# A change to a kernel

A Trainium2 kernel in raw Bass. Each change is traced through the code before it is run; then its result is given, and at the end why.

## The inputs

The reference program's inputs, by name, type and shape:

~~~text
x: float32 [32, 112, 256]
ctx_1024: float32 [32, 375, 256]
L0_attn_Wq: float32 [256, 256]
L0_attn_bq: float32 [256]
L0_attn_Wk: float32 [256, 256]
L0_attn_bk: float32 [256]
L0_attn_Wv: float32 [256, 256]
L0_attn_bv: float32 [256]
L0_attn_Wo: float32 [256, 256]
L0_attn_bo: float32 [256]
L0_xattn_Wq: float32 [256, 256]
L0_xattn_bq: float32 [256]
L0_xattn_Wk: float32 [256, 256]
L0_xattn_bk: float32 [256]
L0_xattn_Wv: float32 [256, 256]
L0_xattn_bv: float32 [256]
L0_xattn_Wo: float32 [256, 256]
L0_xattn_bo: float32 [256]
L0_ffn_w_gate: float32 [768, 256]
L0_ffn_w_up: float32 [768, 256]
L0_ffn_w_down: float32 [256, 768]
~~~

## The kernel

This version passes the check below. Parts that the changes do not touch are left out, as marked.

~~~python
from contextlib import ExitStack
import numpy as np
import concourse.bass as bass
from concourse import mybir
F32 = mybir.dt.float32
F32R = mybir.dt.float32r
BF16 = mybir.dt.bfloat16
I16 = mybir.dt.int16
U16 = mybir.dt.uint16
ALU = mybir.AluOpType
ACT = mybir.ActivationFunctionType
AX = mybir.AxisListType
B, L, S, D = 32, 112, 375, 256
H, HD = 16, 16
P = 128
KT = D // P
OCT, QUAD = 8, 4
NC = 3
C = S // NC
SP = S + 1
NU = KT * NC
QW = QUAD * L
HALF_ROWS = QUAD * HD
BANK = 512
SCALE = HD ** -0.5
EPS = 1e-5
F = 768
FT = F // P
GT = 4 * L
NG = B * L // GT
QBLK = 32
QMAX = 2.0 ** 15 - 1.0
WMAX = 2.0 ** 3 - 1.0
TINY = 1e-12
SIGQ = 65536.0
LOW = 15
HIGH = -16
STAGES = 7
FIRST = 1 - STAGES
LOOP_FROM = 2
LOOP_PAIRS = (B - STAGES - LOOP_FROM) // 2
LOOP_TO = LOOP_FROM + 2 * LOOP_PAIRS
WORK_USES = (
# ... lines 44 to 48 left out
SLOT_USES = (
# ... lines 50 to 52 left out
WORK_OF = {use: bank for bank, uses in enumerate(WORK_USES) for use, _ in uses}
SLOT_OF = {unit: slot for slot, uses in enumerate(SLOT_USES) for unit, _ in uses}
def before(uses, use, batch):
    place = [u for u, _ in uses].index(use)
    i = batch - uses[place][1]
    while i >= FIRST:
        for name, stage in reversed(uses[:place]):
            if 0 <= i + stage < B:
                yield name, i + stage
        place, i = len(uses), i - 1
class Batch:
    def __init__(self, pair, off):
        self.pair, self.off = pair, off
        self.par = off % 2
        self.looped = not isinstance(pair, int)
    def plus(self, d):
        return Batch(self.pair, self.off + d)
    def back(self, d):
        return Batch(self.pair, self.off - d)
    def exists(self):
        return self.looped or 0 <= self.off < B
# ... lines 74 to 80 left out
        return sum(1 for _ in before(WORK_USES[WORK_OF[use]], use, self.off))
# ... lines 82 to 86 left out
        last = sum(1 for _ in before(uses, use, self.off + 2 * (LOOP_PAIRS - 1)))
# ... lines 88 to 92 left out
def wait(eng, sem, value):
    if isinstance(value, int) and value <= 0:
        return
    eng.wait_ge(sem, value)
def decoder(nc, a, out, x2_dram):
    with ExitStack() as persist:
        def keep(name, shape, dt=F32):
            return persist.enter_context(nc.sbuf_tensor(name, shape, dt))
        ident = keep("ident", [P, P])
        x2T_all = keep("x2T_all", [P, KT, B * L])
        xmax_all = keep("xmax_all", [P, B])
        wT = {n: [keep(f"{n}T_{p}", [P, KT, F], F32R) for p in ("hi", "lo")] for n in ("w_up", "w_gate")}
        w_down = keep("w_down", [P, KT, F])
# ... lines 106 to 110 left out
class AttentionConstants:
    def __init__(self, ctx, nc, a, x2T_all):
        def sb(name, shape, dt=F32):
            return ctx.enter_context(nc.sbuf_tensor(name, shape, dt))
        self.a = a
        self.const_ld = ctx.enter_context(nc.semaphore("const_ld"))
        self.cleared = ctx.enter_context(nc.semaphore("alibi_cleared"))
# ... lines 118 to 134 left out
        N_CONST = len(names) + len(columns) + len(rows) + 7
# ... lines 136 to 152 left out
        for dst, src in ((self.mask8, "mask8"), (self.even_odd, "even_odd"), (self.sel_raw, "sel")):
# ... lines 154 to 164 left out
def quantise_weights(nc, a, ident, wT, w_down, constants):
    NB = KT * F // QBLK
    with ExitStack() as ctx:
        def sb(name, shape, dt=F32):
            return ctx.enter_context(nc.sbuf_tensor(name, shape, dt))
        def sem(name):
            return ctx.enter_context(nc.semaphore(name))
# ... lines 172 to 176 left out
        scale = {n: sb(f"scale_{n}", [P, NB]) for n in order}
        inverse = {n: sb(f"inverse_{n}", [P, NB]) for n in order}
        bank = [ctx.enter_context(nc.psum_tensor(f"wbank{p}", [P, BANK], F32)) for p in range(2)]
        HALF = F // 2
        N_FILLS = 2 * KT
        loaded = {n: sem(f"loaded_{n}") for n in order}
        ident_ld, step_done, value_done = sem("ident_ld"), sem("step_done"), sem("value_done")
        turned, hi_done, lo_done = sem("turned"), sem("hi_done"), sem("lo_done")
        block = ctx.enter_context(nc.Block())
        @block.sync
        def _(sp):
            for n in load_order:
                sp.dma_start(raw[n][:].rearrange("p (t b) e -> p t (b e)", t=a[n].shape[0] // P),
                             a[n].rearrange("(t p) i -> p t i", p=P)).then_inc(loaded[n], 16)
            sp.dma_start(ident[:], a["ident"]).then_inc(ident_ld, 16)
            constants.load_weights(sp, constants.names)
# ... lines 193 to 223 left out
        def _(pool):
            constants.clear_alibi(pool)
        @block.scalar
        def _(act):
            constants.load_columns(act)
            constants.load_rows(act)
            constants.load_alibi(act)
            for f in range(2 * N_FILLS):
                n, k, h = order[f // N_FILLS], (f // 2) % KT, f % 2
                act.wait_ge(turned, f + 1)
                act.activation(wT[n][0][:, k, h * HALF:(h + 1) * HALF], bank[f % 2][:, 0:HALF], ACT.Copy)\
                    .then_inc(hi_done, 1)
        @block.tensor
        def _(pe):
            pe.wait_ge(ident_ld, 16)
            for f in range(2 * N_FILLS):
                e, k, h = f // N_FILLS, (f // 2) % KT, f % 2
                pe.wait_ge(value_done, (1, 3)[e])
                if f >= 2:
                    pe.wait_ge(lo_done, f - 1)
                rows = value[order[e]][:].rearrange("p (t b) e -> p t (b e)", t=FT)
                for j in range(FT // 2):
                    ins = pe.transpose(bank[f % 2][:, j * P:(j + 1) * P],
                                       rows[:, h * (FT // 2) + j, k * P:(k + 1) * P], ident[:])
                ins.then_inc(turned, 1)
def attention(nc, a, ident, x2T_all, xmax_all, x2_dram, constants):
    with ExitStack() as ctx:
        def sb(name, shape, dt=F32):
            return ctx.enter_context(nc.sbuf_tensor(name, shape, dt))
        def sem(name):
            return ctx.enter_context(nc.semaphore(name))
# ... lines 255 to 257 left out
        half = sb("half", [P, 1])
# ... lines 259 to 300 left out
        score = [ctx.enter_context(nc.psum_tensor(f"score{p}", [P, 2, BANK], F32)) for p in range(2)]
        work = [ctx.enter_context(nc.psum_tensor(f"work{p}", [P, BANK], F32)) for p in range(2)]
        outX = ctx.enter_context(nc.psum_tensor("outX", [P, KT, 2 * L], F32))
        maxT = ctx.enter_context(nc.psum_tensor("maxT", [P, BANK], F32))
# ... lines 305 to 346 left out
        block = ctx.enter_context(nc.Block())
# ... lines 348 to 362 left out
            def step(n0, n1, n2, n3, n4, n5, n6):
                if n5:
                    load_x(n5)
                    load_ctx(n5)
                if n0:
                    save_x2(n0)
# ... lines 369 to 409 left out
            def step(n0, n1, n2, n3, n4, n5, n6):
                if n5:
                    add_output_bias(n5)
                if n4:
                    diagonal_queries(n4, 0)
                if n2:
                    inverse_root(n2, 1)
                if n6:
                    diagonal_keys(n6, 0)
                    diagonal_keys(n6, 1)
                if n4:
                    diagonal_queries(n4, 1)
                if n5:
                    inverse_root(n5, 0)
                    add_output_bias_2(n5)
# ... lines 425 to 687 left out
            def largest(n):
                dve.wait_ge(x2_done, n.times(1, 1))
                dve.tensor_reduce(xmax_all[0:L, bass.ds(n.times(1), 1)], x2[:], AX.X, ALU.max,
                                  apply_absolute_value=True).then_inc(xmax_done, 1)
# ... lines 692 to 1024 left out
def feed_forward(nc, out, x2_dram, ident, x2T_all, xmax_all, wT, w_down):
    with ExitStack() as keep:
        def sb(name, shape, dt=F32):
            return keep.enter_context(nc.sbuf_tensor(name, shape, dt))
        U = sb("U", [P, NG, FT, GT])
        up_q = sb("up_q", [P, NG, FT, GT], I16)
        tiny = {n: sb(n, [P, 1]) for n in (
            "x_scale", "x_inv", "up_scale", "up_inv", "gate_scale", "gate_inv",
            "glu_unit", "glu_scale", "glu_inv", "h_unit", "h_scale", "h_inv")}
        ones = sb("ones", [P, P])
        wd = [t[:].rearrange("p k n -> p (k n)").rearrange("p (m n) -> p m n", m=FT) for t in wT["w_gate"]]
        with ExitStack() as parts:
            xh = [[parts.enter_context(nc.sbuf_tensor(f"xq{q}_{p}", [P, KT, GT], F32R)) for p in ("hi", "lo")]
                  for q in range(2)]
            gate_product(nc, x2T_all, xmax_all, wT["w_gate"], ident, ones, U, xh, tiny)
            gated(nc, x2T_all, wT["w_up"], w_down, wd, ident, ones, U, up_q, xh, tiny)
            hidden_values(nc, x2T_all, wT["w_up"], w_down, ident, ones, U, up_q, xh, tiny)
        down(nc, out, x2_dram, x2T_all, wT["w_up"], wd, U, up_q, tiny)
class GlobalMax:
    def __init__(self, ctx, nc, name, ones, ident, bank):
        self.ones, self.ident, self.bank = ones, ident, bank
        self.diag = ctx.enter_context(nc.sbuf_tensor(f"{name}_diag", [P, P], F32))
        self.col = ctx.enter_context(nc.sbuf_tensor(f"{name}_col", [P, 1], F32))
        self.top = ctx.enter_context(nc.sbuf_tensor(f"{name}_top", [P, 1], F32))
        self.col_done = ctx.enter_context(nc.semaphore(f"{name}_col_done"))
        self.diag_done = ctx.enter_context(nc.semaphore(f"{name}_diag_done"))
        self.spread = ctx.enter_context(nc.semaphore(f"{name}_spread"))
        self.top_done = ctx.enter_context(nc.semaphore(f"{name}_top_done"))
    def vector(self, dve, maxima):
        self.spread_out(dve, maxima)
        self.gather(dve)
    def spread_out(self, dve, maxima):
        dve.tensor_reduce(self.col[:], maxima, AX.X, ALU.max).then_inc(self.col_done, 1)
        dve.wait_ge(self.col_done, 1)
        dve.tensor_scalar(self.diag[:], self.ident[:], self.col[:, 0:1], None, ALU.mult).then_inc(self.diag_done, 1)
    def gather(self, dve):
        dve.wait_ge(self.spread, 1)
        dve.tensor_reduce(self.top[:], self.bank, AX.X, ALU.max).then_inc(self.top_done, 1)
        dve.wait_ge(self.top_done, 1)
    def tensor(self, pe):
        pe.wait_ge(self.diag_done, 1)
        pe.matmul(self.bank, self.ones[:], self.diag[:], start=True, stop=True).then_inc(self.spread, 1)
HG = FT // 2
NH = 2 * NG
def xpart(x2T_all, g, part_):
    return x2T_all[:].bitcast(I16)[:, :, bass.ds(g * (2 * GT) + part_ * GT, GT)]
def half_of(t, g, h):
    return t[:, bass.ds(g, 1), h * HG:(h + 1) * HG, :].rearrange("p o m t -> p (o m) t")
def over_groups(eng, step):
    for g in range(2):
        step(g, g, False)
    with eng.Fori(1, NG // 2 - 1) as r:
        for p in range(2):
            step(r * 2 + p, p, False)
    for g in (NG - 2, NG - 1):
        step(g, g % 2, g == NG - 1)
def float_parts(act, x2T_all, xh, g, p, product, x_parts):
    wait(act, product, g * 2 - 2)
    act.activation(xh[p][0][:], xpart(x2T_all, g, 0), ACT.Copy)
    act.activation(xh[p][1][:], xpart(x2T_all, g, 1), ACT.Copy).then_inc(x_parts, 1)
def products(pe, w, xh, bank, g, p, x_parts, product, freed):
    pe.wait_ge(x_parts, g + 1)
    for h in range(2):
        wait(pe, freed, g * 2 + (h - 1))
        for m in range(h * HG, (h + 1) * HG):
            for k in range(KT):
                lhs = [x[:, k, m * P:(m + 1) * P] for x in w]
                rhs = [x[:, k, :] for x in xh[p]]
                dst = bank[h][:, m % HG, 0:GT]
                pe.matmul(dst, lhs[0], rhs[0], start=(k == 0), stop=False)
                pe.matmul(dst, lhs[0], rhs[1], start=False, stop=False)
                ins = pe.matmul(dst, lhs[1], rhs[0], start=False, stop=(k == KT - 1))
        ins.then_inc(product, 1)
class Steps:
    def __init__(self, dve, sem):
        self.dve, self.sem, self.count = dve, sem, 0
    def done(self, ins):
        self.count += 1
        ins.then_inc(self.sem, 1)
        self.dve.wait_ge(self.sem, self.count)
    def quantiser(self, top, unit, scale, inv):
        self.done(self.dve.tensor_scalar(scale[:], top[:], unit[:, 0:1], None, ALU.mult))
        self.done(self.dve.tensor_scalar(scale[:], scale[:], 1.0 / QMAX, TINY, ALU.mult, ALU.max))
        self.done(self.dve.reciprocal(inv[:], scale[:]))
        self.done(self.dve.tensor_scalar(inv[:], inv[:], unit[:, 0:1], None, ALU.mult))
def gate_product(nc, x2T_all, xmax_all, w_gate, ident, ones, U, xh, tiny):
    with ExitStack() as ctx:
        def sem(name):
            return ctx.enter_context(nc.semaphore(name))
        xq = ctx.enter_context(nc.sbuf_tensor("xq", [P, KT, GT], I16))
        maxima = ctx.enter_context(nc.sbuf_tensor("gate_maxima", [P, NG], F32))
        bank = [ctx.enter_context(nc.psum_tensor(f"gbank{h}", [P, HG, BANK], F32)) for h in range(2)]
        spread = [ctx.enter_context(nc.psum_tensor(f"gspread{p}", [P, BANK], F32)) for p in range(2)]
        ones_done, steps, xq_done, xpart_done = (sem(f"g{n}") for n in ("ones_done", "steps", "xq_done", "xpart_done"))
        x_parts, product, stored, maxed = (sem(f"g{n}") for n in ("x_parts", "product", "stored", "maxed"))
        top = [GlobalMax(ctx, nc, n, ones, ident, spread[k][:, 0:P]) for k, n in enumerate(("x_top", "gate_top"))]
        block = ctx.enter_context(nc.Block())
        @block.gpsimd
        def _(pool):
            pool.memset(ones[:], 1.0).then_inc(ones_done, 1)
        @block.scalar
        def _(act):
            def parts(g, p):
                act.wait_ge(xpart_done, g + 1)
                float_parts(act, x2T_all, xh, g, p, product, x_parts)
            def step(g, p, last):
                if not last:
                    parts(g + 1, 1 - p)
                for h in range(2):
                    act.wait_ge(product, g * 2 + (h + 1))
                    act.activation(half_of(U, g, h), bank[h][:, :, 0:GT], ACT.Copy).then_inc(stored, 1)
            parts(0, 0)
            over_groups(act, step)
        @block.vector
        def _(dve):
            def quantise_x(g):
                wait(dve, xpart_done, g)
                dve.tensor_scalar(xq[:], x2T_all[:, :, bass.ds(g * GT, GT)], tiny["x_inv"][:, 0:1], None,
                                  ALU.mult).then_inc(xq_done, 1)
                dve.wait_ge(xq_done, g + 1)
                dve.tensor_scalar(xpart(x2T_all, g, 0), xq[:], HIGH, None, ALU.bitwise_and)
                dve.tensor_scalar(xpart(x2T_all, g, 1), xq[:], LOW, None, ALU.bitwise_and).then_inc(xpart_done, 1)
            def step(g, p, last):
                if not last:
                    quantise_x(g + 1)
                dve.wait_ge(stored, g * 2 + 2)
                dve.tensor_reduce(maxima[:, bass.ds(g, 1)], U[:, bass.ds(g, 1)], AX.XYZ, ALU.max,
                                  apply_absolute_value=True).then_inc(maxed, 1)
            top[0].vector(dve, xmax_all[:])
            small = Steps(dve, steps)
            small.done(dve.tensor_scalar(tiny["x_scale"][:], top[0].top[:], 1.0 / QMAX, TINY, ALU.mult, ALU.max))
            small.done(dve.reciprocal(tiny["x_inv"][:], tiny["x_scale"][:]))
            quantise_x(0)
            over_groups(dve, step)
            dve.wait_ge(maxed, NG)
            top[1].vector(dve, maxima[:])
            small.quantiser(top[1].top, tiny["x_scale"], tiny["gate_scale"], tiny["gate_inv"])
        @block.tensor
        def _(pe):
            pe.wait_ge(ones_done, 1)
            top[0].tensor(pe)
            over_groups(pe, lambda g, p, last: products(pe, w_gate, xh, bank, g, p, x_parts, product, stored))
            top[1].tensor(pe)
def gated(nc, x2T_all, w_up, w_down, wd, ident, ones, U, up_q, xh, tiny):
    with ExitStack() as ctx:
        def sem(name):
            return ctx.enter_context(nc.semaphore(name))
        room = up_q[:].rearrange("p g m t -> p (g m t)")
        N = HG * GT
        sig = [room[:, 2 * k * N:2 * (k + 1) * N].bitcast(F32).rearrange("p (m t) -> p m t", m=HG) for k in range(2)]
        gate_q = [room[:, (4 + k) * N:(5 + k) * N].rearrange("p (m t) -> p m t", m=HG) for k in range(2)]
        sig_q = [room[:, (6 + k) * N:(7 + k) * N].bitcast(U16).rearrange("p (m t) -> p m t", m=HG) for k in range(2)]
        maxima = {n: ctx.enter_context(nc.sbuf_tensor(f"{n}_maxima", [P, NH], F32)) for n in ("up", "glu")}
        bank = [ctx.enter_context(nc.psum_tensor(f"ubank{h}", [P, HG, BANK], F32)) for h in range(2)]
        spare = [ctx.enter_context(nc.psum_tensor(f"uspare{p}", [P, BANK], F32)) for p in range(2)]
        turned, hi_done, lo_done, steps = (sem(f"u{n}") for n in ("turned", "hi_done", "lo_done", "steps"))
        x_parts, product, up_maxed = (sem(f"u{n}") for n in ("x_parts", "product", "maxed"))
        gate_q_done, sig_done, sig_q_done = sem("gate_q_done"), sem("sig_done"), sem("sig_q_done")
        glu_done, glu_maxed = sem("glu_done"), sem("glu_maxed")
        top = {n: GlobalMax(ctx, nc, f"{n}_top", ones, ident, spare[k][:, 0:P]) for k, n in enumerate(("up", "glu"))}
        N_FILLS = 2 * KT
        block = ctx.enter_context(nc.Block())
        def down_part(half, f):
            return wd[half][:, (f % 2) * HG:(f % 2 + 1) * HG, (f // 2) * P:(f // 2 + 1) * P]
        @block.scalar
        def _(act):
            for f in range(N_FILLS):
                act.wait_ge(turned, f + 1)
                act.activation(down_part(0, f), spare[f % 2][:, 0:HG * P].rearrange("p (m n) -> p m n", m=HG),
                               ACT.Copy).then_inc(hi_done, 1)
            def sigmoid(g, h):
                wait(act, glu_done, g * 2 + (h - 1))
                act.activation(gate_q[h], half_of(U, g, h), ACT.Copy, scale=tiny["gate_inv"][:, 0:1])\
                    .then_inc(gate_q_done, 1)
                act.wait_ge(gate_q_done, g * 2 + (h + 1))
                act.activation(sig[h], gate_q[h], ACT.Sigmoid, scale=tiny["gate_scale"][:, 0:1]).then_inc(sig_done, 1)
                act.wait_ge(sig_done, g * 2 + (h + 1))
                act.activation(sig_q[h], sig[h], ACT.Copy, scale=SIGQ).then_inc(sig_q_done, 1)
            def step(g, p, last):
                if not last:
                    float_parts(act, x2T_all, xh, g + 1, 1 - p, product, x_parts)
                sigmoid(g, 0)
                sigmoid(g, 1)
            float_parts(act, x2T_all, xh, 0, 0, product, x_parts)
            over_groups(act, step)
        @block.vector
        def _(dve):
            for f in range(N_FILLS):
                dve.wait_ge(hi_done, f + 1)
                dve.tensor_tensor(down_part(1, f), spare[f % 2][:, 0:HG * P].rearrange("p (m n) -> p m n", m=HG),
                                  down_part(0, f).bitcast(F32), ALU.subtract).then_inc(lo_done, 1)
            def largest_up(g, h):
                dve.wait_ge(product, g * 2 + (h + 1))
                dve.tensor_reduce(maxima["up"][:, bass.ds(g * 2 + h, 1)], bank[h][:, :, 0:GT], AX.XY, ALU.max,
                                  apply_absolute_value=True).then_inc(up_maxed, 1)
            def glu(g, h):
                dve.wait_ge(sig_q_done, g * 2 + (h + 1))
                dve.tensor_tensor(half_of(U, g, h), gate_q[h], sig_q[h], ALU.mult).then_inc(glu_done, 1)
            def largest_glu(g, h):
                dve.wait_ge(glu_done, g * 2 + (h + 1))
                dve.tensor_reduce(maxima["glu"][:, bass.ds(g * 2 + h, 1)], half_of(U, g, h), AX.XY, ALU.max,
                                  apply_absolute_value=True).then_inc(glu_maxed, 1)
            def step(g, p, last):
                for h in range(2):
                    largest_up(g, h)
                    glu(g, h)
                    if h:
                        largest_glu(g, 0)
                    elif not isinstance(g, int) or g > 0:
                        largest_glu(g - 1, 1)
            over_groups(dve, step)
            dve.wait_ge(up_maxed, NH)
            top["up"].spread_out(dve, maxima["up"][:])
            largest_glu(NG - 1, 1)
            dve.wait_ge(glu_maxed, NH)
            top["glu"].spread_out(dve, maxima["glu"][:])
            top["up"].gather(dve)
            small = Steps(dve, steps)
            small.quantiser(top["up"].top, tiny["x_scale"], tiny["up_scale"], tiny["up_inv"])
            top["glu"].gather(dve)
            small.done(dve.tensor_scalar(tiny["glu_unit"][:], tiny["gate_scale"][:], 1.0 / SIGQ, None, ALU.mult))
            small.quantiser(top["glu"].top, tiny["glu_unit"], tiny["glu_scale"], tiny["glu_inv"])
        @block.tensor
        def _(pe):
            for f in range(N_FILLS):
                if f >= 2:
                    pe.wait_ge(lo_done, f - 1)
                for j in range(HG):
                    m = (f % 2) * HG + j
                    ins = pe.transpose(spare[f % 2][:, j * P:(j + 1) * P], w_down[:, f // 2, m * P:(m + 1) * P], ident[:])
                ins.then_inc(turned, 1)
            over_groups(pe, lambda g, p, last: products(pe, w_up, xh, bank, g, p, x_parts, product, up_maxed))
            pe.wait_ge(lo_done, N_FILLS)
            top["up"].tensor(pe)
            top["glu"].tensor(pe)
def hidden_values(nc, x2T_all, w_up, w_down, ident, ones, U, up_q, xh, tiny):
    with ExitStack() as ctx:
        def sem(name):
            return ctx.enter_context(nc.semaphore(name))
        ints = w_down[:].rearrange("p k n -> p (k n)").bitcast(I16)
        glu_q = [ints[:, h * HG * GT:(h + 1) * HG * GT].rearrange("p (m t) -> p m t", m=HG) for h in range(2)]
        maxima = ctx.enter_context(nc.sbuf_tensor("h_maxima", [P, NH], F32))
        bank = [ctx.enter_context(nc.psum_tensor(f"hbank{h}", [P, HG, BANK], F32)) for h in range(2)]
        spread = ctx.enter_context(nc.psum_tensor("hspread", [P, BANK], F32))
        x_parts, product, steps = (sem(f"h{n}") for n in ("x_parts", "product", "steps"))
        glu_q_done, up_q_done, h_done, h_maxed = sem("glu_q_done"), sem("up_q_done"), sem("h_done"), sem("h_maxed")
        top = GlobalMax(ctx, nc, "h_top", ones, ident, spread[:, 0:P])
        block = ctx.enter_context(nc.Block())
        @block.scalar
        def _(act):
            def step(g, p, last):
                if not last:
                    float_parts(act, x2T_all, xh, g + 1, 1 - p, product, x_parts)
                for h in range(2):
                    wait(act, h_done, g * 2 + (h - 1))
                    act.activation(glu_q[h], half_of(U, g, h), ACT.Copy, scale=tiny["glu_inv"][:, 0:1])\
                        .then_inc(glu_q_done, 1)
                    act.wait_ge(product, g * 2 + (h + 1))
                    act.activation(half_of(up_q, g, h), bank[h][:, :, 0:GT], ACT.Copy, scale=tiny["up_inv"][:, 0:1])\
                        .then_inc(up_q_done, 1)
            float_parts(act, x2T_all, xh, 0, 0, product, x_parts)
            over_groups(act, step)
        @block.vector
        def _(dve):
            def hidden(g, h):
                dve.wait_ge(glu_q_done, g * 2 + (h + 1))
                dve.wait_ge(up_q_done, g * 2 + (h + 1))
                dve.tensor_tensor(half_of(U, g, h), glu_q[h], half_of(up_q, g, h), ALU.mult).then_inc(h_done, 1)
            def largest(g, h):
                dve.wait_ge(h_done, g * 2 + (h + 1))
                dve.tensor_reduce(maxima[:, bass.ds(g * 2 + h, 1)], half_of(U, g, h), AX.XY, ALU.max,
                                  apply_absolute_value=True).then_inc(h_maxed, 1)
            def step(g, p, last):
                hidden(g, 0)
                if not isinstance(g, int) or g > 0:
                    largest(g - 1, 1)
                hidden(g, 1)
                largest(g, 0)
            over_groups(dve, step)
            largest(NG - 1, 1)
            dve.wait_ge(h_maxed, NH)
            top.vector(dve, maxima[:])
            small = Steps(dve, steps)
            small.done(dve.tensor_scalar(tiny["h_unit"][:], tiny["glu_scale"][:], tiny["up_scale"][:, 0:1], None, ALU.mult))
            small.quantiser(top.top, tiny["h_unit"], tiny["h_scale"], tiny["h_inv"])
        @block.tensor
        def _(pe):
            over_groups(pe, lambda g, p, last: products(pe, w_up, xh, bank, g, p, x_parts, product, up_q_done))
            top.tensor(pe)
def down(nc, out, x2_dram, x2T_all, w_up, wd, U, up_q, tiny):
    TG = GT // L
    PAIR = 2 * L
    with ExitStack() as ctx:
        def sb(name, shape, dt=F32):
            return ctx.enter_context(nc.sbuf_tensor(name, shape, dt))
        def sem(name):
            return ctx.enter_context(nc.semaphore(name))
        room = x2T_all[:].rearrange("p k n -> p (k n)")
# ... lines 1323 to 1336 left out
        half = sb("fhalf", [L, 1])
        obank = [ctx.enter_context(nc.psum_tensor(f"obank{p}", [P, BANK], F32)) for p in range(4)]
# ... lines 1339 to 1344 left out
        block = ctx.enter_context(nc.Block())
        @block.sync
        def _(sp):
            def load(n, par):
                sp.dma_start(x2[par], x2_dram[bass.ds(n, 1)].rearrange("o l d -> (o l) d")).then_inc(x2_ld[par], 16)
            def store(n, par, count):
                sp.wait_ge(res_done, count)
                sp.dma_start(out[bass.ds(n, 1)].rearrange("o l d -> (o l) d"), res[par]).then_inc(out_st[par], 16)
            for t in range(TG):
                load(t, t)
            with sp.Fori(0, NG - 1) as g:
                for t in range(TG):
                    sp.wait_ge(resid_done, g * TG + (t + 1))
                    load(g * TG + (t + TG), t)
                    store(g * TG + t, t % 2, g * TG + (t + 1))
            for t in range(TG):
                store(B - TG + t, t % 2, B - TG + t + 1)
            for p in range(2):
                sp.wait_ge(out_st[p], 16 * (B // 2))
        @block.gpsimd
        def _(pool):
            pool.memset(half[:], -0.5).then_inc(half_done, 1)
            pool.wait_ge(half_done, 1)
            def root(count, p):
                pool.wait_ge(fvar_done, count)
                pool.tensor_tensor(rstd[p][:], vare[p][:], half[:], ALU.pow).then_inc(frstd_done, 1)
            with pool.Fori(0, NG) as g:
                for t in range(TG):
                    root(g * TG + (t + 1), t % 2)
        @block.scalar
        def _(act):
            def ints(g, q):
                wait(act, split_done, g * 2 + (q - 1))
                act.activation(hq[q], U[:, bass.ds(g, 1), :, q * PAIR:(q + 1) * PAIR].rearrange("p o m t -> p (o m) t"),
                               ACT.Copy, scale=tiny["h_inv"][:, 0:1]).then_inc(ints_done, 1)
            def floats(g, q):
                act.wait_ge(split_done, g * 2 + (q + 1))
# ... lines 1382 to 1409 left out
                dve.scalar_tensor_tensor(r[p], obank[t][0:L, 0:D], tiny["h_scale"][:, 0:1][0:L], x2[t],
                                         ALU.mult, ALU.add).then_inc(resid_done, 1)
# ... lines 1412 to 1461 left out
_INS = {"x": "x", "ctx_1024": "ctx",
# ... lines 1463 to 1471 left out
        for _ in range(3):
# ... lines 1473 to 1488 left out
def kernel(**inputs):
# ... lines 1490 to 1495 left out
    for short, v in given.items():
        arrays[f"in_{short}"] = v
        aps[short] = nc.dram_tensor(f"in_{short}", v.shape, mybir.dt.from_np(v.dtype), kind="ExternalInput").ap()
    out = nc.dram_tensor("out_0", (B, L, D), F32, kind="ExternalOutput").ap()
    x2_dram = nc.dram_tensor("x2_scratch", (B, L, D), F32, kind="Internal").ap()
# ... lines 1501 to 1504 left out
~~~

## The check

Each version is built for the chip and then run in the instruction-level simulator with its race detector on. The run must end, and the outputs must be finite and agree with the reference within bounds. A version can fail by a data race, a semaphore race, a deadlock, NaN or inf, wrong values, a read of memory that it has not written, or a refusal by the build. The simulator fills memory that was never written with NaN and refuses most reads of bytes that still belong to an earlier tile. The race detector takes semaphore waits and drains, with what follows from them, as order. Queue order serves between TensorE's matmuls and transposes, except in the row-tile case below; on another engine it does not order a compute instruction's write after an earlier compute instruction's read, whatever the distance. It also counts as data races, when nothing orders them, two engines on one PSUM bank and 32-partition quadrant, reads included; two matmuls from different row tiles of one tiling mode into one bank and quadrant; and two Pool instructions in which different Q7 cores both read or both write the same 16 partitions, the cores being counted from each operand's start partition. A wait on an engine's compute instruction covers its earlier compute instructions. Most reads of SBUF or PSUM bytes last written under another tensor's name are refused, padding included.

## Change 1, to the kernel above

~~~diff
--- before.py
+++ after.py
@@ -1036,9 +1036,7 @@
         with ExitStack() as parts:
             xh = [[parts.enter_context(nc.sbuf_tensor(f"xq{q}_{p}", [P, KT, GT], F32R)) for p in ("hi", "lo")]
                   for q in range(2)]
-            gate_product(nc, x2T_all, xmax_all, wT["w_gate"], ident, ones, U, xh, tiny)
-            gated(nc, x2T_all, wT["w_up"], w_down, wd, ident, ones, U, up_q, xh, tiny)
-            hidden_values(nc, x2T_all, wT["w_up"], w_down, ident, ones, U, up_q, xh, tiny)
+            gate_and_up(nc, x2T_all, xmax_all, wT["w_gate"], wT["w_up"], w_down, wd, ident, ones, U, up_q, xh, tiny)
         down(nc, out, x2_dram, x2T_all, wT["w_up"], wd, U, up_q, tiny)
 class GlobalMax:
     def __init__(self, ctx, nc, name, ones, ident, bank):
@@ -1078,23 +1076,6 @@
             step(r * 2 + p, p, False)
     for g in (NG - 2, NG - 1):
         step(g, g % 2, g == NG - 1)
-def float_parts(act, x2T_all, xh, g, p, product, x_parts):
-    wait(act, product, g * 2 - 2)
-    act.activation(xh[p][0][:], xpart(x2T_all, g, 0), ACT.Copy)
-    act.activation(xh[p][1][:], xpart(x2T_all, g, 1), ACT.Copy).then_inc(x_parts, 1)
-def products(pe, w, xh, bank, g, p, x_parts, product, freed):
-    pe.wait_ge(x_parts, g + 1)
-    for h in range(2):
-        wait(pe, freed, g * 2 + (h - 1))
-        for m in range(h * HG, (h + 1) * HG):
-            for k in range(KT):
-                lhs = [x[:, k, m * P:(m + 1) * P] for x in w]
-                rhs = [x[:, k, :] for x in xh[p]]
-                dst = bank[h][:, m % HG, 0:GT]
-                pe.matmul(dst, lhs[0], rhs[0], start=(k == 0), stop=False)
-                pe.matmul(dst, lhs[0], rhs[1], start=False, stop=False)
-                ins = pe.matmul(dst, lhs[1], rhs[0], start=False, stop=(k == KT - 1))
-        ins.then_inc(product, 1)
 class Steps:
     def __init__(self, dve, sem):
         self.dve, self.sem, self.count = dve, sem, 0
@@ -1107,34 +1088,107 @@
         self.done(self.dve.tensor_scalar(scale[:], scale[:], 1.0 / QMAX, TINY, ALU.mult, ALU.max))
         self.done(self.dve.reciprocal(inv[:], scale[:]))
         self.done(self.dve.tensor_scalar(inv[:], inv[:], unit[:, 0:1], None, ALU.mult))
-def gate_product(nc, x2T_all, xmax_all, w_gate, ident, ones, U, xh, tiny):
+def gate_and_up(nc, x2T_all, xmax_all, w_gate, w_up, w_down, wd, ident, ones, U, up_q, xh, tiny):
+    GATE, UP, HIDDEN = 0, 1, 2
+    N = HG * GT
+    N_FILLS = 2 * KT
     with ExitStack() as ctx:
+        def sb(name, shape, dt=F32):
+            return ctx.enter_context(nc.sbuf_tensor(name, shape, dt))
         def sem(name):
             return ctx.enter_context(nc.semaphore(name))
-        xq = ctx.enter_context(nc.sbuf_tensor("xq", [P, KT, GT], I16))
-        maxima = ctx.enter_context(nc.sbuf_tensor("gate_maxima", [P, NG], F32))
+        xq = sb("xq", [P, KT, GT], I16)
+        maxima = {n: sb(f"{n}_maxima", [P, NH]) for n in ("gate", "up", "glu", "h")}
+        room = up_q[:].rearrange("p g m t -> p (g m t)")
+        sig = [room[:, 2 * k * N:2 * (k + 1) * N].bitcast(F32).rearrange("p (m t) -> p m t", m=HG) for k in range(2)]
+        gate_q = [room[:, (4 + k) * N:(5 + k) * N].rearrange("p (m t) -> p m t", m=HG) for k in range(2)]
+        sig_q = [room[:, (6 + k) * N:(7 + k) * N].bitcast(U16).rearrange("p (m t) -> p m t", m=HG) for k in range(2)]
+        ints = w_down[:].rearrange("p k n -> p (k n)").bitcast(I16)
+        glu_q = [ints[:, h * N:(h + 1) * N].rearrange("p (m t) -> p m t", m=HG) for h in range(2)]
         bank = [ctx.enter_context(nc.psum_tensor(f"gbank{h}", [P, HG, BANK], F32)) for h in range(2)]
-        spread = [ctx.enter_context(nc.psum_tensor(f"gspread{p}", [P, BANK], F32)) for p in range(2)]
+        spare = [ctx.enter_context(nc.psum_tensor(f"gspare{p}", [P, BANK], F32)) for p in range(2)]
         ones_done, steps, xq_done, xpart_done = (sem(f"g{n}") for n in ("ones_done", "steps", "xq_done", "xpart_done"))
-        x_parts, product, stored, maxed = (sem(f"g{n}") for n in ("x_parts", "product", "stored", "maxed"))
-        top = [GlobalMax(ctx, nc, n, ones, ident, spread[k][:, 0:P]) for k, n in enumerate(("x_top", "gate_top"))]
+        x_parts, product = sem("x_parts"), sem("product")
+        gate_stored, gate_maxed, gate_ready = sem("gate_stored"), sem("gate_maxed"), sem("gate_ready")
+        turned, hi_done, lo_done = sem("d_turned"), sem("d_hi_done"), sem("d_lo_done")
+        up_maxed, scales_ready = sem("up_maxed"), sem("scales_ready")
+        gate_q_done, sig_done, sig_q_done = sem("gate_q_done"), sem("sig_done"), sem("sig_q_done")
+        glu_done, glu_maxed = sem("glu_done"), sem("glu_maxed")
+        glu_q_done, up_q_done, h_done, h_maxed = sem("glu_q_done"), sem("up_q_done"), sem("h_done"), sem("h_maxed")
+        TURN = HG * P
+        places = {"x": spare[1][:, TURN:TURN + P], "gate": spare[0][:, TURN:TURN + P], "up": spare[1][:, TURN:TURN + P],
+                  "glu": spare[0][:, TURN:TURN + P], "h": spare[1][:, TURN:TURN + P]}
+        top = {n: GlobalMax(ctx, nc, f"{n}_top", ones, ident, place) for n, place in places.items()}
         block = ctx.enter_context(nc.Block())
+        def down_part(half, f):
+            return wd[half][:, (f % 2) * HG:(f % 2 + 1) * HG, (f // 2) * P:(f // 2 + 1) * P]
+        def turned_rows(f):
+            return spare[f % 2][:, 0:TURN].rearrange("p (m n) -> p m n", m=HG)
         @block.gpsimd
         def _(pool):
             pool.memset(ones[:], 1.0).then_inc(ones_done, 1)
         @block.scalar
         def _(act):
-            def parts(g, p):
-                act.wait_ge(xpart_done, g + 1)
-                float_parts(act, x2T_all, xh, g, p, product, x_parts)
-            def step(g, p, last):
+            def parts(stage, g, p):
+                wait(act, product, g * 2 + (stage * NH - 2))
+                act.activation(xh[p][0][:], xpart(x2T_all, g, 0), ACT.Copy)
+                act.activation(xh[p][1][:], xpart(x2T_all, g, 1), ACT.Copy).then_inc(x_parts, 1)
+            def store_gate(g, h):
+                act.wait_ge(product, g * 2 + (h + 1))
+                act.activation(half_of(U, g, h), bank[h][:, :, 0:GT], ACT.Copy).then_inc(gate_stored, 1)
+            def gate_step(g, p, last):
+                store_gate(g, 0)
+                if last:
+                    parts(UP, 0, 0)
+                else:
+                    act.wait_ge(xpart_done, g + 2)
+                    parts(GATE, g + 1, 1 - p)
+                store_gate(g, 1)
+            def down_high(f):
+                act.wait_ge(turned, f + 1)
+                act.activation(down_part(0, f), turned_rows(f), ACT.Copy).then_inc(hi_done, 1)
+            def sigmoid(g, h):
+                wait(act, glu_done, g * 2 + (h - 1))
+                act.activation(gate_q[h], half_of(U, g, h), ACT.Copy, scale=tiny["gate_inv"][:, 0:1])\
+                    .then_inc(gate_q_done, 1)
+                act.wait_ge(gate_q_done, g * 2 + (h + 1))
+                act.activation(sig[h], gate_q[h], ACT.Sigmoid, scale=tiny["gate_scale"][:, 0:1]).then_inc(sig_done, 1)
+                act.wait_ge(sig_done, g * 2 + (h + 1))
+                act.activation(sig_q[h], sig[h], ACT.Copy, scale=SIGQ).then_inc(sig_q_done, 1)
+            def up_step(g, p, last):
+                sigmoid(g, 0)
+                if isinstance(g, int) and g == 0:
+                    down_high(2)
+                    down_high(3)
+                if last:
+                    parts(HIDDEN, 0, 0)
+                else:
+                    parts(UP, g + 1, 1 - p)
+                sigmoid(g, 1)
+            def glu_integers(g, h):
+                wait(act, h_done, g * 2 + (h - 1))
+                act.activation(glu_q[h], half_of(U, g, h), ACT.Copy, scale=tiny["glu_inv"][:, 0:1])\
+                    .then_inc(glu_q_done, 1)
+            def up_integers(g, h):
+                act.wait_ge(product, g * 2 + (HIDDEN * NH + h + 1))
+                act.activation(half_of(up_q, g, h), bank[h][:, :, 0:GT], ACT.Copy, scale=tiny["up_inv"][:, 0:1])\
+                    .then_inc(up_q_done, 1)
+            def hidden_step(g, p, last):
+                up_integers(g, 0)
+                glu_integers(g, 0)
                 if not last:
-                    parts(g + 1, 1 - p)
-                for h in range(2):
-                    act.wait_ge(product, g * 2 + (h + 1))
-                    act.activation(half_of(U, g, h), bank[h][:, :, 0:GT], ACT.Copy).then_inc(stored, 1)
-            parts(0, 0)
-            over_groups(act, step)
+                    parts(HIDDEN, g + 1, 1 - p)
+                up_integers(g, 1)
+                glu_integers(g, 1)
+            act.wait_ge(xpart_done, 1)
+            parts(GATE, 0, 0)
+            over_groups(act, gate_step)
+            down_high(0)
+            down_high(1)
+            act.wait_ge(gate_ready, 1)
+            over_groups(act, up_step)
+            act.wait_ge(scales_ready, 1)
+            over_groups(act, hidden_step)
         @block.vector
         def _(dve):
             def quantise_x(g):
@@ -1144,173 +1198,136 @@
                 dve.wait_ge(xq_done, g + 1)
                 dve.tensor_scalar(xpart(x2T_all, g, 0), xq[:], HIGH, None, ALU.bitwise_and)
                 dve.tensor_scalar(xpart(x2T_all, g, 1), xq[:], LOW, None, ALU.bitwise_and).then_inc(xpart_done, 1)
-            def step(g, p, last):
+            def largest_of_U(n, stored, maxed, g, h):
+                dve.wait_ge(stored, g * 2 + (h + 1))
+                dve.tensor_reduce(maxima[n][:, bass.ds(g * 2 + h, 1)], half_of(U, g, h), AX.XY, ALU.max,
+                                  apply_absolute_value=True).then_inc(maxed, 1)
+            def largest_gate(g, h):
+                largest_of_U("gate", gate_stored, gate_maxed, g, h)
+            def gate_step(g, p, last):
+                if not isinstance(g, int) or g > 0:
+                    largest_gate(g - 1, 1)
                 if not last:
                     quantise_x(g + 1)
-                dve.wait_ge(stored, g * 2 + 2)
-                dve.tensor_reduce(maxima[:, bass.ds(g, 1)], U[:, bass.ds(g, 1)], AX.XYZ, ALU.max,
-                                  apply_absolute_value=True).then_inc(maxed, 1)
-            top[0].vector(dve, xmax_all[:])
-            small = Steps(dve, steps)
-            small.done(dve.tensor_scalar(tiny["x_scale"][:], top[0].top[:], 1.0 / QMAX, TINY, ALU.mult, ALU.max))
-            small.done(dve.reciprocal(tiny["x_inv"][:], tiny["x_scale"][:]))
-            quantise_x(0)
-            over_groups(dve, step)
-            dve.wait_ge(maxed, NG)
-            top[1].vector(dve, maxima[:])
-            small.quantiser(top[1].top, tiny["x_scale"], tiny["gate_scale"], tiny["gate_inv"])
-        @block.tensor
-        def _(pe):
-            pe.wait_ge(ones_done, 1)
-            top[0].tensor(pe)
-            over_groups(pe, lambda g, p, last: products(pe, w_gate, xh, bank, g, p, x_parts, product, stored))
-            top[1].tensor(pe)
-def gated(nc, x2T_all, w_up, w_down, wd, ident, ones, U, up_q, xh, tiny):
-    with ExitStack() as ctx:
-        def sem(name):
-            return ctx.enter_context(nc.semaphore(name))
-        room = up_q[:].rearrange("p g m t -> p (g m t)")
-        N = HG * GT
-        sig = [room[:, 2 * k * N:2 * (k + 1) * N].bitcast(F32).rearrange("p (m t) -> p m t", m=HG) for k in range(2)]
-        gate_q = [room[:, (4 + k) * N:(5 + k) * N].rearrange("p (m t) -> p m t", m=HG) for k in range(2)]
-        sig_q = [room[:, (6 + k) * N:(7 + k) * N].bitcast(U16).rearrange("p (m t) -> p m t", m=HG) for k in range(2)]
-        maxima = {n: ctx.enter_context(nc.sbuf_tensor(f"{n}_maxima", [P, NH], F32)) for n in ("up", "glu")}
-        bank = [ctx.enter_context(nc.psum_tensor(f"ubank{h}", [P, HG, BANK], F32)) for h in range(2)]
-        spare = [ctx.enter_context(nc.psum_tensor(f"uspare{p}", [P, BANK], F32)) for p in range(2)]
-        turned, hi_done, lo_done, steps = (sem(f"u{n}") for n in ("turned", "hi_done", "lo_done", "steps"))
-        x_parts, product, up_maxed = (sem(f"u{n}") for n in ("x_parts", "product", "maxed"))
-        gate_q_done, sig_done, sig_q_done = sem("gate_q_done"), sem("sig_done"), sem("sig_q_done")
-        glu_done, glu_maxed = sem("glu_done"), sem("glu_maxed")
-        top = {n: GlobalMax(ctx, nc, f"{n}_top", ones, ident, spare[k][:, 0:P]) for k, n in enumerate(("up", "glu"))}
-        N_FILLS = 2 * KT
-        block = ctx.enter_context(nc.Block())
-        def down_part(half, f):
-            return wd[half][:, (f % 2) * HG:(f % 2 + 1) * HG, (f // 2) * P:(f // 2 + 1) * P]
-        @block.scalar
-        def _(act):
-            for f in range(N_FILLS):
-                act.wait_ge(turned, f + 1)
-                act.activation(down_part(0, f), spare[f % 2][:, 0:HG * P].rearrange("p (m n) -> p m n", m=HG),
-                               ACT.Copy).then_inc(hi_done, 1)
-            def sigmoid(g, h):
-                wait(act, glu_done, g * 2 + (h - 1))
-                act.activation(gate_q[h], half_of(U, g, h), ACT.Copy, scale=tiny["gate_inv"][:, 0:1])\
-                    .then_inc(gate_q_done, 1)
-                act.wait_ge(gate_q_done, g * 2 + (h + 1))
-                act.activation(sig[h], gate_q[h], ACT.Sigmoid, scale=tiny["gate_scale"][:, 0:1]).then_inc(sig_done, 1)
-                act.wait_ge(sig_done, g * 2 + (h + 1))
-                act.activation(sig_q[h], sig[h], ACT.Copy, scale=SIGQ).then_inc(sig_q_done, 1)
-            def step(g, p, last):
-                if not last:
-                    float_parts(act, x2T_all, xh, g + 1, 1 - p, product, x_parts)
-                sigmoid(g, 0)
-                sigmoid(g, 1)
-            float_parts(act, x2T_all, xh, 0, 0, product, x_parts)
-            over_groups(act, step)
-        @block.vector
-        def _(dve):
-            for f in range(N_FILLS):
+                largest_gate(g, 0)
+            def down_low(f):
                 dve.wait_ge(hi_done, f + 1)
-                dve.tensor_tensor(down_part(1, f), spare[f % 2][:, 0:HG * P].rearrange("p (m n) -> p m n", m=HG),
-                                  down_part(0, f).bitcast(F32), ALU.subtract).then_inc(lo_done, 1)
+                dve.tensor_tensor(down_part(1, f), turned_rows(f), down_part(0, f).bitcast(F32), ALU.subtract)\
+                    .then_inc(lo_done, 1)
             def largest_up(g, h):
-                dve.wait_ge(product, g * 2 + (h + 1))
+                dve.wait_ge(product, g * 2 + (UP * NH + h + 1))
                 dve.tensor_reduce(maxima["up"][:, bass.ds(g * 2 + h, 1)], bank[h][:, :, 0:GT], AX.XY, ALU.max,
                                   apply_absolute_value=True).then_inc(up_maxed, 1)
             def glu(g, h):
                 dve.wait_ge(sig_q_done, g * 2 + (h + 1))
                 dve.tensor_tensor(half_of(U, g, h), gate_q[h], sig_q[h], ALU.mult).then_inc(glu_done, 1)
             def largest_glu(g, h):
-                dve.wait_ge(glu_done, g * 2 + (h + 1))
-                dve.tensor_reduce(maxima["glu"][:, bass.ds(g * 2 + h, 1)], half_of(U, g, h), AX.XY, ALU.max,
-                                  apply_absolute_value=True).then_inc(glu_maxed, 1)
-            def step(g, p, last):
-                for h in range(2):
-                    largest_up(g, h)
-                    glu(g, h)
-                    if h:
-                        largest_glu(g, 0)
-                    elif not isinstance(g, int) or g > 0:
-                        largest_glu(g - 1, 1)
-            over_groups(dve, step)
+                largest_of_U("glu", glu_done, glu_maxed, g, h)
+            def up_step(g, p, last):
+                largest_up(g, 0)
+                glu(g, 0)
+                if isinstance(g, int) and g == 0:
+                    down_low(2)
+                    down_low(3)
+                else:
+                    largest_glu(g - 1, 1)
+                largest_up(g, 1)
+                glu(g, 1)
+                largest_glu(g, 0)
+            def hidden(g, h):
+                dve.wait_ge(glu_q_done, g * 2 + (h + 1))
+                dve.wait_ge(up_q_done, g * 2 + (h + 1))
+                dve.tensor_tensor(half_of(U, g, h), glu_q[h], half_of(up_q, g, h), ALU.mult).then_inc(h_done, 1)
+            def largest_hidden(g, h):
+                largest_of_U("h", h_done, h_maxed, g, h)
+            def hidden_step(g, p, last):
+                hidden(g, 0)
+                if not isinstance(g, int) or g > 0:
+                    largest_hidden(g - 1, 1)
+                hidden(g, 1)
+                largest_hidden(g, 0)
+            top["x"].vector(dve, xmax_all[:])
+            small = Steps(dve, steps)
+            small.done(dve.tensor_scalar(tiny["x_scale"][:], top["x"].top[:], 1.0 / QMAX, TINY, ALU.mult, ALU.max))
+            small.done(dve.reciprocal(tiny["x_inv"][:], tiny["x_scale"][:]))
+            quantise_x(0)
+            over_groups(dve, gate_step)
+            largest_gate(NG - 1, 1)
+            dve.wait_ge(gate_maxed, NH)
+            top["gate"].spread_out(dve, maxima["gate"][:])
+            down_low(0)
+            down_low(1)
+            top["gate"].gather(dve)
+            small.quantiser(top["gate"].top, tiny["x_scale"], tiny["gate_scale"], tiny["gate_inv"])
+            dve.tensor_scalar(tiny["glu_unit"][:], tiny["gate_scale"][:], 1.0 / SIGQ, None, ALU.mult)\
+                .then_inc(gate_ready, 1)
+            over_groups(dve, up_step)
             dve.wait_ge(up_maxed, NH)
             top["up"].spread_out(dve, maxima["up"][:])
             largest_glu(NG - 1, 1)
             dve.wait_ge(glu_maxed, NH)
             top["glu"].spread_out(dve, maxima["glu"][:])
             top["up"].gather(dve)
-            small = Steps(dve, steps)
             small.quantiser(top["up"].top, tiny["x_scale"], tiny["up_scale"], tiny["up_inv"])
             top["glu"].gather(dve)
-            small.done(dve.tensor_scalar(tiny["glu_unit"][:], tiny["gate_scale"][:], 1.0 / SIGQ, None, ALU.mult))
+            dve.wait_ge(gate_ready, 1)
             small.quantiser(top["glu"].top, tiny["glu_unit"], tiny["glu_scale"], tiny["glu_inv"])
+            dve.tensor_scalar(tiny["h_unit"][:], tiny["glu_scale"][:], tiny["up_scale"][:, 0:1], None, ALU.mult)\
+                .then_inc(scales_ready, 1)
+            over_groups(dve, hidden_step)
+            largest_hidden(NG - 1, 1)
+            dve.wait_ge(h_maxed, NH)
+            top["h"].vector(dve, maxima["h"][:])
+            small.quantiser(top["h"].top, tiny["h_unit"], tiny["h_scale"], tiny["h_inv"])
         @block.tensor
         def _(pe):
-            for f in range(N_FILLS):
+            def products(stage, w, g, p, h, freed, freed_before):
+                pe.wait_ge(x_parts, g + (stage * NG + 1))
+                if isinstance(g, int) and g == 0:
+                    if freed_before is not None:
+                        pe.wait_ge(freed_before, NH - 1 + h)
+                else:
+                    pe.wait_ge(freed, g * 2 + (h - 1))
+                for m in range(h * HG, (h + 1) * HG):
+                    for k in range(KT):
+                        lhs = [x[:, k, m * P:(m + 1) * P] for x in w]
+                        rhs = [x[:, k, :] for x in xh[p]]
+                        dst = bank[h][:, m % HG, 0:GT]
+                        pe.matmul(dst, lhs[0], rhs[0], start=(k == 0), stop=False)
+                        pe.matmul(dst, lhs[0], rhs[1], start=False, stop=False)
+                        ins = pe.matmul(dst, lhs[1], rhs[0], start=False, stop=(k == KT - 1))
+                ins.then_inc(product, 1)
+            def turn_down(f):
                 if f >= 2:
                     pe.wait_ge(lo_done, f - 1)
                 for j in range(HG):
                     m = (f % 2) * HG + j
                     ins = pe.transpose(spare[f % 2][:, j * P:(j + 1) * P], w_down[:, f // 2, m * P:(m + 1) * P], ident[:])
                 ins.then_inc(turned, 1)
-            over_groups(pe, lambda g, p, last: products(pe, w_up, xh, bank, g, p, x_parts, product, up_maxed))
-            pe.wait_ge(lo_done, N_FILLS)
-            top["up"].tensor(pe)
-            top["glu"].tensor(pe)
-def hidden_values(nc, x2T_all, w_up, w_down, ident, ones, U, up_q, xh, tiny):
-    with ExitStack() as ctx:
-        def sem(name):
-            return ctx.enter_context(nc.semaphore(name))
-        ints = w_down[:].rearrange("p k n -> p (k n)").bitcast(I16)
-        glu_q = [ints[:, h * HG * GT:(h + 1) * HG * GT].rearrange("p (m t) -> p m t", m=HG) for h in range(2)]
-        maxima = ctx.enter_context(nc.sbuf_tensor("h_maxima", [P, NH], F32))
-        bank = [ctx.enter_context(nc.psum_tensor(f"hbank{h}", [P, HG, BANK], F32)) for h in range(2)]
-        spread = ctx.enter_context(nc.psum_tensor("hspread", [P, BANK], F32))
-        x_parts, product, steps = (sem(f"h{n}") for n in ("x_parts", "product", "steps"))
-        glu_q_done, up_q_done, h_done, h_maxed = sem("glu_q_done"), sem("up_q_done"), sem("h_done"), sem("h_maxed")
-        top = GlobalMax(ctx, nc, "h_top", ones, ident, spread[:, 0:P])
-        block = ctx.enter_context(nc.Block())
-        @block.scalar
-        def _(act):
-            def step(g, p, last):
-                if not last:
-                    float_parts(act, x2T_all, xh, g + 1, 1 - p, product, x_parts)
+            def gate_step(g, p, last):
                 for h in range(2):
-                    wait(act, h_done, g * 2 + (h - 1))
-                    act.activation(glu_q[h], half_of(U, g, h), ACT.Copy, scale=tiny["glu_inv"][:, 0:1])\
-                        .then_inc(glu_q_done, 1)
-                    act.wait_ge(product, g * 2 + (h + 1))
-                    act.activation(half_of(up_q, g, h), bank[h][:, :, 0:GT], ACT.Copy, scale=tiny["up_inv"][:, 0:1])\
-                        .then_inc(up_q_done, 1)
-            float_parts(act, x2T_all, xh, 0, 0, product, x_parts)
-            over_groups(act, step)
-        @block.vector
-        def _(dve):
-            def hidden(g, h):
-                dve.wait_ge(glu_q_done, g * 2 + (h + 1))
-                dve.wait_ge(up_q_done, g * 2 + (h + 1))
-                dve.tensor_tensor(half_of(U, g, h), glu_q[h], half_of(up_q, g, h), ALU.mult).then_inc(h_done, 1)
-            def largest(g, h):
-                dve.wait_ge(h_done, g * 2 + (h + 1))
-                dve.tensor_reduce(maxima[:, bass.ds(g * 2 + h, 1)], half_of(U, g, h), AX.XY, ALU.max,
-                                  apply_absolute_value=True).then_inc(h_maxed, 1)
-            def step(g, p, last):
-                hidden(g, 0)
-                if not isinstance(g, int) or g > 0:
-                    largest(g - 1, 1)
-                hidden(g, 1)
-                largest(g, 0)
-            over_groups(dve, step)
-            largest(NG - 1, 1)
-            dve.wait_ge(h_maxed, NH)
-            top.vector(dve, maxima[:])
-            small = Steps(dve, steps)
-            small.done(dve.tensor_scalar(tiny["h_unit"][:], tiny["glu_scale"][:], tiny["up_scale"][:, 0:1], None, ALU.mult))
-            small.quantiser(top.top, tiny["h_unit"], tiny["h_scale"], tiny["h_inv"])
-        @block.tensor
-        def _(pe):
-            over_groups(pe, lambda g, p, last: products(pe, w_up, xh, bank, g, p, x_parts, product, up_q_done))
-            top.tensor(pe)
+                    products(GATE, w_gate, g, p, h, gate_stored, None)
+            def up_step(g, p, last):
+                products(UP, w_up, g, p, 0, up_maxed, gate_stored)
+                if isinstance(g, int) and g == 0:
+                    top["gate"].tensor(pe)
+                    turn_down(2)
+                    turn_down(3)
+                products(UP, w_up, g, p, 1, up_maxed, gate_stored)
+            def hidden_step(g, p, last):
+                for h in range(2):
+                    products(HIDDEN, w_up, g, p, h, up_q_done, up_maxed)
+                if isinstance(g, int) and g == 0:
+                    top["up"].tensor(pe)
+                    top["glu"].tensor(pe)
+            pe.wait_ge(ones_done, 1)
+            top["x"].tensor(pe)
+            over_groups(pe, gate_step)
+            turn_down(0)
+            turn_down(1)
+            over_groups(pe, up_step)
+            over_groups(pe, hidden_step)
+            top["h"].tensor(pe)
 def down(nc, out, x2_dram, x2T_all, w_up, wd, U, up_q, tiny):
     TG = GT // L
     PAIR = 2 * L
~~~

### Trace

1. The diff in order.
   - The call site: three calls become one `gate_and_up`, under the same `xh`.
   - `float_parts` and `products` are removed. They reappear as nested functions with stage offsets.
   - Buffers: `xq`, four `[P, NH]` maxima and five `GlobalMax` sets. The views `sig`, `gate_q`, `sig_q` lie in `up_q`, and `glu_q` in `w_down`.
   - PSUM: `gbank0/1` of three banks each, and `gspare0/1` of one each. Transposes take columns 0:384; the maxima products take 384:512 of the same banks.
   - ACT: gate, up and hidden steps, with `down_high` 0 and 1 between gate and up, 2 and 3 inside up step 0.
   - DVE: the same stages, with `down_low` 0 and 1 between `spread_out` and `gather` of the gate maximum.
   - PE: one stream; `top["gate"].tensor` and `turn_down(2)`, `(3)` sit in up step 0.

2. Constants and space. GT=448, NG=8, NH=16, HG=3, N=1344, N_FILLS=4, TURN=384. PSUM: 3+3+1+1=8 banks, and 384+128=512 columns fill one bank exactly. SBUF per partition, printed tensors: U 86016, up_q 43008, x2T_all 28672, wT 24576, w_down 6144, xh 14336, ones and ident 1024, xmax_all 128, xq 1792, five diagonals 2560, maxima 256, columns 10×4, tiny 12×4. The sum is 208600 bytes. The Trainium skill (SBUF) gives about 208 KiB usable. The margin is about 4200 bytes; rounding the 22 one-column tensors up to 32 bytes adds only 616. Lines 106 to 110 are left out, so an unseen allocation cannot be counted; the printed ones fit.

3. `parts` and `xh`. Is a buffer overwritten while matmuls read it? For global group G = 8*stage+g, the wait is `product >= 2G-2`. `xh[p]` was last read by G-2, whose products end at count 2(G-2)+2 = 2G-2. G=1 skips at 0; G=2 waits 2; G=8 waits 14; G=16 waits 30; G=23 waits 44. NG is even, so parity carries across stages. PE waits `x_parts >= G+1`, from 1 to 24. Both counts match.

4. Product banks. Gate: PE for g=1 waits `gate_stored` 1 and 2, for g=7 13 and 14. Up g=0 waits `gate_stored` 15 and 16, exactly `store_gate(7,0)` and `(7,1)`. Hidden g=0 waits `up_maxed` 15 and 16, and hidden g=7 waits `up_q_done` 13 and 14. Every reader of `bank[h]` is covered.

5. Gate-stage deadlock. DVE step 0 quantises group 1 before waiting `gate_stored` 1. ACT stores (0,0), needs `xpart_done` 2, then splits group 1 and stores (0,1). DVE step 1 needs `gate_stored` 2, already on its way. A middle step 4 has the same shape: DVE waits 8, then quantises group 5, while ACT waits `xpart_done` 6 after `store_gate(4,0)`. At step 7 nothing is quantised and `parts(UP,0,0)` has no missing producer. No cycle appears.

6. SBUF aliases. `down_part` writes `w_gate` after `turned >= 1`; that transpose follows all gate matmuls on PE, so their reads are covered. Hidden writes to `up_q` follow `scales_ready`, after the final `glu` read. `glu_q` writes `w_down` elements 0:2688 of 3072 after all four transposes were awaited through `turned`. These close.

7. Spare banks, first use. `top["x"].tensor` writes `spare[1]` 384:512 and DVE gathers it. `turn_down(1)` later writes `spare[1]`; gather leads to `top_done`, `xpart_done`, `x_parts`, then PE. Ordered.

8. Bank `spare[0]` around the gate maximum. Can the matmul of `top["gate"].tensor` meet the readers of fill 0? The DVE lines are `top["gate"].spread_out(...)`, `down_low(0)`, `down_low(1)`, `top["gate"].gather(dve)`. `diag_done` is raised before `down_low(0)`. PE runs `turn_down(0)`, `turn_down(1)`, the 18 matmuls of up (0,0), then `pe.wait_ge(self.diag_done, 1)` and a matmul into `spare[0]` 384:512. Its waits so far are `x_parts` 9, `gate_stored` 15 and `diag_done` 1. ACT's `down_high(0)` and DVE's `down_low(0)` read `spare[0]` 0:384. `x_parts` 9 comes from `parts(UP,0,0)`, before `store_gate(7,1)` and therefore before `down_high(0)`. `diag_done` follows `gate_stored` 16, also before `down_high(0)`. Neither `hi_done` nor `lo_done` is waited before this matmul. A PE write and ACT and DVE reads share a bank and all four quadrants with no order between them.

9. Does disjointness of columns rescue it? The Trainium skill (PSUM) says engines collide by bank and quadrant, whatever the columns, and the race detector here counts that too. The 18 matmuls may delay the write past the reads in time, but they are no semaphore order. The question stays open against the kernel.

10. The next instruction on PE. `turn_down(2)` waits `lo_done >= 1`, raised by `down_low(0)`, and transposes into `spare[0]` 0:384. DVE's gather waits `spread` 1 and reads `spare[0]` 384:512. Does anything put the gather first? `lo_done` 1 and even `lo_done` 2 are raised before the gather in DVE order. PE waits neither `top_done` nor `gate_ready` before `turn_down(2)`. If `lo_done` is already up, the transposes follow right behind the matmul whose increment releases the gather. This is a second unordered pair, and on such a schedule the accesses can also coincide in time.

11. In the earlier code all transposes ended at `pe.wait_ge(lo_done, N_FILLS)` before `top["up"]`. The gate maximum also had its own PSUM tensor in a separate function. Both separations are gone from the gate maximum here.

12. Later maxima. The diagonal of `up` is made after `down_low(3)` on DVE, so `spare[1]` is free for its matmul; the `glu` diagonal likewise covers the `spare[0]` readers. `h` reuses `spare[1]` after the DVE gather of `up`. These are ordered.

13. Remaining progress. PE's `turn_down(2)` and `(3)` need `lo_done` 1 and 2, made without waiting on the gather. The gather needs `spread`, issued before them. ACT reaches `down_high(2)` after `gate_ready` and `sigmoid(0,0)`; DVE runs `glu(0,0)` before `down_low(2)`. PE needs `x_parts` 9 only for up (0,1), so no cycle forms. `glu_unit` is waited for through `gate_ready` before use. `h_unit` is read by the final quantiser long after `scales_ready`, which DVE itself does not await directly; ACT awaits it and returns `glu_q_done`, which DVE awaits. Arithmetic and integer dtypes are those of the earlier version.

14. Weighing. No hang, range or value fault comes first in the printed lines. The missing orders on `spare[0]` are structural and hold on every schedule: the gate matmul against fill 0's readers, and `turn_down(2)` against the gate gather. The forecast is a data race reported as a PSUM bank conflict in the passage from gate to up.

Verdict before the run: it fails with a data race (chance of passing: 5 in 100).

### Result

The version failed with a data race.

~~~text
PsumBankConflict: PSUM bank conflict (core 0): PE WRITE(gspare0) and the earlier Activation READ(gspare0) both use PSUM bank 6, partitions 0-31, and nothing orders them: the earlier instruction is Activation instruction #1630 and engine PE is only synchronized with Activation instructions through #1629.
Prior Instruction I-7413 : ACT Activation wait:S[d_turned]>=1 out=[dt.float32r@w_gateT_hi_set:[[1536, 128], [256, 3], [1, 128]]] in=[dt.float32@gspare0_set:[[512, 128], [1, 384]], 0, 1, 0] func=ActivationFunctionType.Copy  update:S[d_hi_done]++1
Current Instruction I-8615 :  PE Matmult wait:S[gate_top_diag_done]>=1 out=[dt.float32@gspare0_set+384:[[512, 128], [1, 128]]] in=[dt.float32@gate_top_diag_set:[[128, 128], [1, 128]], dt.float32@ones_set:[[128, 128], [1, 128]]] start_tensor_calc=True stop_tensor_calc=True tile_size=(128, 128) tile_position=(0, 0)  update:S[gate_top_spread]++1
~~~

## Trying a fix

Step 8 found this: Activation #1630 is `down_high(0)` reading `gspare0`, bank 6; PE's `gate_top_diag_done` matmul is synchronized only through #1629. The repair tried here orders PE after `down_low(0)`. Step 10's pair, `turn_down(2)` against the gate gather, needs `top_done` too.

~~~diff
--- before.py
+++ after.py
@@ -1311,5 +1311,7 @@
                 products(UP, w_up, g, p, 0, up_maxed, gate_stored)
                 if isinstance(g, int) and g == 0:
+                    pe.wait_ge(lo_done, 1)
                     top["gate"].tensor(pe)
+                    pe.wait_ge(top["gate"].top_done, 1)
                     turn_down(2)
                     turn_down(3)
~~~

`lo_done` 1 covers the DVE read of fill 0 and, through `hi_done` 1, the ACT read. `top_done` 1 covers the gather before `turn_down(2)` reuses the bank. Neither wait closes a cycle: fills 0 and 1 are already issued, the diagonal precedes both `down_low` calls, and the gather needs only the matmul ahead of the second wait. The remaining risk is a later fault that the first report hid. Chance of passing: 91 in 100.

The patched version passed the check.

The run confirms the two waits together; the patched version was not run on a chip. No run had either wait alone, and the message names only the first pair, so the need for the second wait rests on the code read in step 10. The patch cures the fault: its two waits order the pairs of steps 8 and 10. "the gather needs only the matmul" is false: `down_low(1)` stands before it and waits `hi_done` 2. Calling `spread_out` after `down_low(0)` would also mend the first pair.

## Why change 1 failed

Two engines may not use one PSUM bank and quadrant without order, whatever the columns. The check states it, and the Trainium skill's PSUM page gives it for the silicon. Before the change the gate maximum had its own PSUM tensor, in a function without transposes.

The result on a chip can be harmed: the chip does not arbitrate, and simultaneous accesses raise an error and corrupt reads. The 18 matmuls may keep the reported pair apart in time. The gather, released by the gate matmul, and `turn_down(2)`, queued right behind that matmul, can overlap where `down_low(1)` has ended by then.

The trace in hindsight. Step 8 decided it. The message names its ACT read; the DVE read in `down_low(0)` is unordered in the same way but is not named.

Step 13 is false where it says "PE needs `x_parts` 9 only for up (0,1)". `products` waits `g + (stage * NG + 1)` = 9 for both halves, so up (0,0) waits for it too, as step 8 had it. No cycle follows, because ACT raises 9 before `store_gate(7,1)`.

The second pair of step 10 was reported by no run; in the patched version `turn_down(2)` follows a wait for `top_done`. The build and the pass settle the space doubt of step 2, which left lines 106 to 110 uncounted.

To carry over. When a merge puts two uses into one PSUM bank and quadrant, check that each engine's accesses there are ordered with those of the other engines, directly or through a chain of waits. A semaphore raised before an access does not cover it, and disjoint columns do not help.
